# Packing the 64-row tail of the feed-forward dimension: one shared gate/up slot and a stacked high/low final down chunk

A Trainium2 kernel in raw Bass, reviewed for correctness before it was run.

## The reference

~~~python
import numpy as np
import jax
import jax.numpy as jnp
def _softmax(x, axis=-1):
    return jax.nn.softmax(x, axis=axis)
def _gelu(x):
    return jax.nn.gelu(x, approximate=True)
def _silu(x):
    return jax.nn.silu(x)
def _sigmoid(x):
    return jax.nn.sigmoid(x)
def _layernorm(x, axis=-1, eps=1e-05):
    m = jnp.mean(x, axis=axis, keepdims=True)
    v = jnp.var(x, axis=axis, keepdims=True)
    return (x - m) / jnp.sqrt(v + eps)
def _scatter_add(tgt, idx, src, axis=0):
    return tgt.at[idx].add(src)
def _segment_sum(src, seg, n):
    return jax.ops.segment_sum(src, seg, n)
kernel_name = 'mk_adaln_d1_jaxref_r4_f17831'
def setup_inputs(seed: int=0):
    np.random.seed(seed)
    _w = jnp.asarray
    def _L0_attn_setup():
        import jax, jax.numpy as jnp
        import numpy as np
        B, S, HIDDEN = (2, 512, 1024)
        TP = 2
        PART = HIDDEN // TP
        NUM_HEADS = 16 // TP
        HEAD_DIM = PART // NUM_HEADS
        MASKED_BIAS = -10000.0
        key = jax.random.key(seed)
        k_x, k_wq, k_bq, k_wo, k_bo = jax.random.split(key, 5)
        x = jax.random.normal(k_x, (B, S, HIDDEN), dtype=jnp.float32)
        w_qkv = jax.random.normal(k_wq, (3 * PART, HIDDEN), dtype=jnp.float32) * 0.02
        b_qkv = jax.random.normal(k_bq, (3 * PART,), dtype=jnp.float32) * 0.02
        w_o = jax.random.normal(k_wo, (HIDDEN, PART), dtype=jnp.float32) * 0.02
        b_o = jax.random.normal(k_bo, (HIDDEN,), dtype=jnp.float32) * 0.02
        return {'x': x, 'w_qkv': w_qkv, 'b_qkv': b_qkv, 'w_o': w_o, 'b_o': b_o}
    _L0_attn_in = _L0_attn_setup()
    def _L0_ffn_setup():
        import jax, jax.numpy as jnp
        import numpy as np
        D_MODEL = 1024
        D_FF = 2752
        key = jax.random.key(seed)
        k1, k2, k3, k4 = jax.random.split(key, 4)
        x = jax.random.normal(k1, (2, 512, D_MODEL), dtype=jnp.float32)
        W_gate = jax.random.normal(k2, (D_FF, D_MODEL), dtype=jnp.float32) * D_MODEL ** (-0.5)
        W_up = jax.random.normal(k3, (D_FF, D_MODEL), dtype=jnp.float32) * D_MODEL ** (-0.5)
        W_down = jax.random.normal(k4, (D_MODEL, D_FF), dtype=jnp.float32) * D_FF ** (-0.5)
        return {'x': x, 'W_gate': W_gate, 'W_up': W_up, 'W_down': W_down}
    _L0_ffn_in = _L0_ffn_setup()
    _L0_c = _w((lambda *s: np.random.randn(*s).astype(np.float32) * 0.05)(4, 1024))
    _L0_wmod = _w((lambda *s: np.random.randn(*s).astype(np.float32) * 0.05)(1024, 6 * 1024) * 1024 ** (-0.5))
    _d = {'L0_attn_x': _L0_attn_in['x'], 'L0_attn_w_qkv': _L0_attn_in['w_qkv'], 'L0_attn_b_qkv': _L0_attn_in['b_qkv'], 'L0_attn_w_o': _L0_attn_in['w_o'], 'L0_attn_b_o': _L0_attn_in['b_o'], 'L0_ffn_W_gate': _L0_ffn_in['W_gate'], 'L0_ffn_W_up': _L0_ffn_in['W_up'], 'L0_ffn_W_down': _L0_ffn_in['W_down'], 'L0_c': _L0_c, 'L0_wmod': _L0_wmod}
    _x0 = _d['L0_attn_x']
    _d['L0_attn_x'] = jax.random.normal(jax.random.fold_in(jax.random.key(seed), 1), (4, 512, 1024), dtype=_x0.dtype)
    del _x0
    return _d
def reference(L0_attn_x, L0_attn_w_qkv, L0_attn_b_qkv, L0_attn_w_o, L0_attn_b_o, L0_ffn_W_gate, L0_ffn_W_up, L0_ffn_W_down, L0_c, L0_wmod):
    def _L0_attn_ref(x, w_qkv, b_qkv, w_o, b_o):
        import jax, jax.numpy as jnp
        import numpy as np
        B, S, HIDDEN = (2, 512, 1024)
        TP = 2
        PART = HIDDEN // TP
        NUM_HEADS = 16 // TP
        HEAD_DIM = PART // NUM_HEADS
        MASKED_BIAS = -10000.0
        b, s, _ = x.shape
        qkv = x @ w_qkv.T + b_qkv
        q, k, v = jnp.split(qkv, 3, axis=-1)
        def to_heads(a):
            return a.reshape(b, s, NUM_HEADS, HEAD_DIM).transpose(0, 2, 1, 3)
        q, k, v = (to_heads(q), to_heads(k), to_heads(v))
        scores = jnp.einsum('bhfc,bhtc->bhft', k, q)
        causal = jnp.triu(jnp.ones((s, s), dtype=bool))
        scores = jnp.where(causal[None, None], scores, MASKED_BIAS)
        attn = jax.nn.softmax(scores, axis=-2)
        vals = jnp.einsum('bhft,bhfc->bhtc', attn, v)
        vals = vals.transpose(0, 2, 1, 3).reshape(b, s, PART)
        out = vals @ w_o.T + b_o
        return out
    def _L0_ffn_ref(x, W_gate, W_up, W_down):
        import jax, jax.numpy as jnp
        import numpy as np
        D_MODEL = 1024
        D_FF = 2752
        out_shape = x.shape[:-1] + (W_down.shape[0],)
        xf = x.reshape(-1, x.shape[-1])
        up = jnp.einsum('td,fd->tf', xf, W_up)
        gate = jax.nn.silu(jnp.einsum('td,fd->tf', xf, W_gate))
        h = gate * up
        y = jnp.einsum('tf,df->td', h, W_down)
        return y.reshape(out_shape)
    x = L0_attn_x
    mod = (_silu(L0_c) @ L0_wmod).reshape(L0_c.shape[0], 6, 1, -1)
    sa, ca, ga, sb, cb, gb = (mod[:, 0], mod[:, 1], mod[:, 2], mod[:, 3], mod[:, 4], mod[:, 5])
    ga = (2 * (ga >= 0) - 1) * jnp.maximum(jnp.abs(ga), 0.25)
    gb = (2 * (gb >= 0) - 1) * jnp.maximum(jnp.abs(gb), 0.25)
    h = _layernorm(x, axis=-1) * (1 + ca) + sa
    x = x + ga * _L0_attn_ref(h, L0_attn_w_qkv, L0_attn_b_qkv, L0_attn_w_o, L0_attn_b_o)
    h = _layernorm(x, axis=-1) * (1 + cb) + sb
    x = x + gb * _L0_ffn_ref(h, L0_ffn_W_gate, L0_ffn_W_up, L0_ffn_W_down)
    return x
_drawn_inputs = setup_inputs
def setup_inputs(seed=0):
    import zlib
    import numpy as np
    out = dict(_drawn_inputs(seed))
    spreads = {}
    factors = {'L0_attn_b_qkv': 8.0, 'L0_attn_b_o': 8.0}
    for name, (base, spread) in spreads.items():
        noise = np.random.default_rng([zlib.crc32(name.encode()), seed]).standard_normal(out[name].shape)
        drawn = base * np.exp(spread * noise) if base else spread * noise
        out[name] = jnp.asarray(drawn.astype(out[name].dtype))
    for name, factor in factors.items():
        out[name] = (out[name] * factor).astype(out[name].dtype)
    return out
~~~

## The kernel before

This version passed the check below.

Parts that the change does not touch are left out, as marked.

~~~python
from contextlib import ExitStack
import concourse.bass as bass
from concourse import mybir
F32 = mybir.dt.float32
F32R = mybir.dt.float32r
I32 = mybir.dt.int32
U32 = mybir.dt.uint32
ALU = mybir.AluOpType
ACT = mybir.ActivationFunctionType
AX = mybir.AxisListType
P = 128
B, S, D = 4, 512, 1024
PART = 512
HEADS, HD = 8, 64
PAIRS = HEADS // 2
F = 2752
FT = -(-F // P)
DK = D // P
TT = S // P
NEG = -10000.0
EPS = 1e-5
W = 1024
RAW, SPLIT, PRO_SPLIT = 4, 2, 4
GATE_SLOTS = 4
MOD_CHUNKS = 6 * D // 512
GATES = {4: (0, 0), 5: (0, 1), 10: (1, 0), 11: (1, 1)}
PRO = ([("mod", n) for n in range(4)] + [("t1", 0), ("mod", 4), ("t1", 1), ("t1", 2), ("mod", 5), ("t1", 3), ("mod", 6),
       ("q", 0), ("mod", 7), ("k", 0), ("mod", 8), ("v", 0), ("mod", 9), ("q", 1), ("mod", 10), ("k", 1), ("mod", 11)])
MOD_T = {1: (0,), 2: (1,), 3: (2, 3), 7: (6,), 8: (7,), 9: (8,), 10: (9,)}
PRO_SLOTS = []
# ... lines 31 to 35 left out
BODY_SLOTS = [("v", 1), ("q", 2), ("k", 2), ("v", 2), ("q", 3), ("k", 3), ("v", 3),
              ("q", 0), ("k", 0), ("v", 0), ("o", 0), ("o", 1), ("o", 2), ("o", 3), ("q", 1), ("k", 1)]
OWN = 7
NEXT = 3
LAST_SLOTS = BODY_SLOTS[:OWN] + BODY_SLOTS[OWN + NEXT:OWN + NEXT + 4]
FILLS = {0: [0], 1: [1], 2: [2, 3], 3: [4, 5], 4: [6], 7: [7], 8: [8], 9: [9]}
T1_STEPS = {5: (0, 1), 6: (2, 3)}
VT_STEPS, VS_STEPS = {1: 1, 3: 2, 5: 3}, {2: 1, 4: 2, 6: 3}
BASE_BODY = len(PRO_SLOTS)
BASE_LAST = BASE_BODY + (B - 1) * len(BODY_SLOTS)
BASE_MLP = BASE_LAST + len(LAST_SLOTS)
MLP_SLOTS = 3 * FT
assert len(BODY_SLOTS) % RAW == 0 and BASE_MLP % RAW == 0 and GATE_SLOTS == RAW and FT % 2 == 0
STRIP = {3: 0, 2: 512, 0: 896, 1: 1024}
STRIPS = 1280
KEYS = {0: 0, 3: 640, 1: 768, 2: 1152}
ZERO = 512
PT = 1408
TP_UNITS = [(0, [(i, 0) for i in range(4)]), (640, [(3, 3), (1, 1), (2, 1), (3, 1)]), (1152, [(2, 2), (3, 2)])]
DOWN_ORDER = (2, 3, 0, 1)
DOWN_UNITS = [(tt, dh) for tt in DOWN_ORDER for dh in range(2)]
FILL_BANK = {("v", 1): 6, ("q", 2): 7, ("k", 2): 6, ("v", 2): 7, ("q", 3): 6, ("k", 3): 7, ("v", 3): 6,
             ("q", 0): 7, ("k", 0): 6, ("v", 0): 7, ("q", 1): 6, ("k", 1): 7}
VT_BANK = {1: 6, 2: 6, 3: 6}
# ... lines 60 to 121 left out
PRO_AT, PRO_N, PRO_FULL = number(prologue_uses())
BODY_AT, BODY_N, BODY_FULL = number(stage_uses(True))
LAST_AT, LAST_N, LAST_FULL = number(stage_uses(False))
# ... lines 125 to 167 left out
def mlp_block(nc, x, c_t, w_mod, w_pairs, b_pairs, w_out, b_out, w_mlp, out):
    ctx = ExitStack()
    with ctx:
        attention_only = ExitStack()
        def sb(name, shape, dt=F32, where=ctx):
            return where.enter_context(nc.sbuf_tensor(name, shape, dt))
        def att(name, shape, dt=F32):
            return sb(name, shape, dt, attention_only)
        def sem(name):
            return ctx.enter_context(nc.semaphore(name))
        gate_rows = nc.dram_tensor("gate_rows", (2, B, D), F32, kind="Internal").ap()
        x1_dram = nc.dram_tensor("x1_dram", (B, P, TT, D), F32, kind="Internal").ap()
        h2_dram = nc.dram_tensor("h2_dram", (B, 2, P, DK, S), F32R, kind="Internal").ap()
# ... lines 181 to 249 left out
        ps = ctx.enter_context(nc.psum_tensor("ps", [P, 8, 512], F32))
# ... lines 251 to 291 left out
        def filled(engine, st, *label):
            how, value = st.filled(*label)
            engine.wait_ge({"w_used": w_used, "xn_used": xn_used}[how] if isinstance(how, str) else bank_full[how], value)
            return st.use(*label)[0]
        def made(engine, st, *label):
# ... lines 297 to 300 left out
        def _(sp):
            def load(n, static_n, src):
                if not isinstance(n, int) or n >= RAW:
                    sp.wait_ge(w_lo, n - RAW + 1)
                sp.dma_start(raw[:, static_n % RAW, :], src).then_inc(w_loaded[static_n % RAW], 16)
            def source(kind, i):
                return {"mod": w_mod, "o": w_out}[kind][i] if kind in ("mod", "o") else w_pairs[3 * i + "qkv".index(kind)]
            sp.dma_start(c_sb[:], c_t).then_inc(c_loaded, 16)
            sp.dma_start(bias[:], b_pairs).then_inc(bias_loaded, 16)
            for n, (kind, i) in enumerate(PRO_SLOTS):
                load(n, n, source(kind, i))
                if n == 3:
                    sp.dma_start(x_next[:], x[0].rearrange("(t p) d -> p t d", p=P)).then_inc(x0_loaded, 16)
                    sp.dma_start(bo_row[:], b_out.partition_broadcast(P)).then_inc(bo_loaded, 16)
            def store_h2(st, units):
                for u in units:
                    tt, kh = divmod(u, 2)
                    sp.wait_ge(t_lo, 2 * (st.x_t2 + tt) + kh + 1)
                    for hl, stage in ((0, vt_h), (1, vt_l)):
                        sp.dma_start(h2_dram[st.b][hl][:, 4 * kh:4 * kh + 4, P * tt:P * tt + P].bitcast(F32),
                                     stage[:, u % 4, :].rearrange("p (k t) -> p k t", k=4).bitcast(F32)
                                     ).then_inc(h2_stored[u % 4], 16)
            for j in range(RAW):
                load(BASE_BODY + j, BASE_BODY + j, source(*BODY_SLOTS[j]))
            with sp.Fori(0, B - 1) as b:
                st = Stage(b, True)
                for j in range(RAW, len(BODY_SLOTS) + RAW):
                    load(st.base + j, BASE_BODY + j, source(*BODY_SLOTS[j % len(BODY_SLOTS)]))
                store_h2(st, range(2 * TT))
            for j in range(RAW, len(LAST_SLOTS)):
                load(BASE_LAST + j, BASE_LAST + j, source(*LAST_SLOTS[j]))
            def load_gate(blk, i, r):
                sp.wait_ge(w_lo, BASE_MLP + MLP_SLOTS * blk + 4 * i + r - RAW + 1)
                sp.dma_start(raw[:, r, :], w_mlp[i * 4 + r]).then_inc(w_loaded[r], 16)
            def load_down(blk):
                with sp.Fori(0, FT // 2) as i:
                    for r in range(2):
                        n = BASE_MLP + MLP_SLOTS * blk + 2 * FT + 2 * i + r
                        sp.wait_ge(w_lo, n - 1)
                        sp.dma_start(raw_down[:, r, :], w_mlp[i * 2 + r + 2 * FT]).then_inc(down_loaded[r], 16)
            last = Stage(B - 1, False)
            for r in range(GATE_SLOTS):
                load_gate(0, 0, r)
            store_h2(last, (0, 1))
            load_gate(0, 1, 0)
            load_gate(0, 1, 1)
            store_h2(last, range(2, 2 * TT))
            load_gate(0, 1, 2)
            load_gate(0, 1, 3)
            with sp.Fori(2, FT // 2) as i:
                for r in range(GATE_SLOTS):
                    load_gate(0, i, r)
            sp.wait_ge(att_done, 4)
            load_down(0)
            with sp.Fori(1, B) as blk:
                with sp.Fori(0, FT // 2) as i:
                    for r in range(GATE_SLOTS):
                        load_gate(blk, i, r)
                load_down(blk)
        @block.gpsimd
        def _(pool):
            pool.sem_inc(stage_clear, 1)
            nc.gpsimd.memset(ident[:], 0.0).then_inc(pool_consts, 1)
            nc.gpsimd.memset(masked[:], 0.0).then_inc(pool_consts, 1)
            pool.wait_ge(pool_consts, 2)
            nc.gpsimd.affine_select(out=ident[:], in_=ident[:], compare_op=ALU.not_equal, fill=1.0, base=0,
                                    pattern=[[-1, P]], channel_multiplier=1).then_inc(consts, 1)
            nc.gpsimd.affine_select(out=masked[:], in_=masked[:], compare_op=ALU.is_ge, fill=1.0, base=0,
                                    pattern=[[-1, P]], channel_multiplier=1).then_inc(consts, 1)
            def t_unit_lo(u_count, dst, tmp, hi):
                pool.wait_ge(t_hi, u_count + 1)
                nc.gpsimd.tensor_tensor(dst, tmp, hi.bitcast(F32), ALU.subtract).then_inc(t_lo, 1)
            def weight_lo(n, static_n):
                pool.wait_ge(w_hi, n + 1)
                pool.wait_ge(w_lo, n)
                hi, lo = split_slot(static_n)
                nc.gpsimd.tensor_tensor(lo, raw[:, static_n % RAW, :], hi.bitcast(F32), ALU.subtract).then_inc(w_lo, 1)
            def t1_units(x0, tiles=range(TT)):
                for tt in tiles:
                    for kh in range(2):
# ... lines 381 to 384 left out
            for i, n in enumerate(sorted(GATES)):
                which, half = GATES[n]
                pool.wait_ge(gate_ready, i + 1)
                src = (gate_row if which == 0 else gate_row2)[:, half, :]
                pool.dma_start(gate_rows[which][:, 512 * half:512 * half + 512], src).then_inc(gate_stored, 16)
            pool.wait_ge(gate_stored, 64)
            def attention(st):
# ... lines 392 to 398 left out
                for s in range(10):
# ... lines 400 to 404 left out
                    if s == 1:
                        pool.wait_ge(bo_loaded, 16)
                        pool.wait_ge(ga_loaded, 16 * b + 16)
                        nc.gpsimd.tensor_tensor(bo_ga, bo_row[:], ga_row[:], ALU.mult).then_inc(x_biased, 1)
                        pool.wait_ge(xc_loaded, 16 * b + 16)
                        pool.wait_ge(x_biased, 5 * b + 1)
# ... lines 411 to 417 left out
                    if s == 5 and not st.next:
                        pool.wait_ge(w_used, BASE_LAST + OWN)
                        load_h2(0)
                pool.wait_ge(x1_ready, b + 1)
# ... lines 422 to 428 left out
            def load_h2(blk):
                pool.dma_start(ht_h[:], h2_dram[blk][0]).then_inc(ht_loaded, 16)
                pool.dma_start(ht_l[:], h2_dram[blk][1]).then_inc(ht_loaded, 16)
            with pool.Fori(0, B - 1) as b:
                attention(Stage(b, True))
            attention(Stage(B - 1, False))
            pool.sem_inc(att_done, 1)
            pool.wait_ge(att_done, 4)
            def mlp(blk, more):
                n0 = BASE_MLP + MLP_SLOTS * blk
                pool.dma_start(x1_sb[:], x1_dram[blk]).then_inc(mlp_loaded, 16)
                pool.dma_start(gb_row[:], gate_rows[1][blk].partition_broadcast(P)).then_inc(mlp_loaded, 16)
                if more:
                    pool.wait_ge(w_used, n0 + 2 * FT)
                    hold(pool, "pool")
                    load_h2(blk + 1)
                for u in range(2 * TT):
                    tt, dh = DOWN_UNITS[u]
                    xs = x1_sb[:, tt, 512 * dh:512 * dh + 512]
                    if u == 0:
                        pool.wait_ge(mlp_loaded, 32 * blk + 32)
                    pool.wait_ge(y_ready, 8 * blk + u + 1)
                    nc.gpsimd.tensor_tensor(xs, xs, y_sb[:, u % 4, :], ALU.add).then_inc(y_added, 1)
                    pool.wait_ge(y_added, 8 * blk + u + 1)
                    hold(pool, "pool")
                    pool.dma_start(out[blk][P * tt:P * tt + P, 512 * dh:512 * dh + 512], xs).then_inc(out_stored, 16)
                pool.wait_ge(out_stored, 128 * blk + 128)
                hold(pool, "pool")
            with pool.Fori(0, B - 1) as blk:
                mlp(blk, True)
            mlp(B - 1, False)
        @block.scalar
        def _(act_e):
            A, COPY = nc.scalar.activation, nc.scalar.copy
            def weight_hi(n, static_n):
                act_e.wait_ge(w_loaded[static_n % RAW], 16 * (n // RAW + 1) if isinstance(n, int)
                              else (16 * (static_n // RAW + 1) + (n - static_n) * (16 // RAW)))
                hi, _ = split_slot(static_n)
                depth = PRO_SPLIT if static_n < BASE_BODY else SPLIT
                if not isinstance(n, int) or n >= depth:
                    act_e.wait_ge(w_used, n - depth + 1)
                COPY(hi, raw[:, static_n % RAW, :]).then_inc(w_hi, 1)
            def t_units(st, name, x0, mod, picked, tiles=range(TT)):
                act_e.wait_ge(mod_picked, picked)
                if st is not pro:
# ... lines 474 to 501 left out
            def vt_evac(st, p):
                bank = filled(act_e, st, "vt", p)
                COPY(v_h[:, p % 2].rearrange("p t c -> p (t c)"), ps[:, bank, :]).then_inc(v_hi, 1)
            def vs_evac(st, p):
                bank = filled(act_e, st, "vs", p)
                COPY(v_tail_h[:, p % 2, :], ps[0:2 * TT, bank, 0:P]).then_inc(tail_hi, 1)
            def pv_evac(st, h):
                rows = slice(HD * (h % 2), HD * (h % 2) + HD)
                bank = filled(act_e, st, "pv", h)
                COPY(vt_h[rows, h // 2, :], ps[rows, bank, :]).then_inc(o_hi, 1)
            def tail_evac(st, h):
                bank = filled(act_e, st, "tail", h)
                COPY(tail_rows[:], ps[0:2 * TT, bank, :]).then_inc(bank_free[bank], 1)
            def tp_evac(st, h, u):
                bank = filled(act_e, st, "tp", h, u)
                o, blocks = TP_UNITS[u]
                n = P * len(blocks)
                COPY(pt_h[:, o:o + n], ps[:, bank, 0:n]).then_inc(pt_hi, 1)
            def softmax(st, h):
                g = 8 * st.b + h
# ... lines 522 to 529 left out
            EVAC = {"q": q_evac, "k": k_evac, "v": v_evac}
            act_e.sem_inc(scores_free, 1)
            act_e.wait_ge(c_loaded, 16)
            A(c_act[:], c_sb[:], ACT.Silu).then_inc(c_silu, 1)
            pro = Prologue()
            def pro_evac(kind, n):
                if kind == "mod":
                    bank = filled(act_e, pro, "mod", n)
                    if n >= 2:
                        made(act_e, pro, "mod", n - 2)
                    COPY(mod_lo[:, n % 2, :], ps[32:32 + B, bank, :]).then_inc(mod_lo_ready, 1)
                    if n == 9:
                        vt_evac(pro, 0)
# ... lines 543 to 554 left out
                    n += 1
                if idx:
                    pro_evac(*PRO[idx - 1])
            pro_evac(*PRO[-1])
            for n in (BASE_BODY, BASE_BODY + 1):
                weight_hi(n, n)
            act_e.wait_ge(gate_stored, 64)
            act_e.wait_ge(mod_picked, 1)
            def gate_hi(n, r, blk, i):
                act_e.wait_ge(w_loaded[r], 16 * (BASE_MLP // RAW + FT // 2 * blk + i + 1))
                COPY(gu_h[:, r, :], raw[:, r, :]).then_inc(w_hi, 1)
            def gate_hi_first(blk, used):
                act_e.wait_ge(w_used, used)
                for r in range(GATE_SLOTS):
                    gate_hi(BASE_MLP + MLP_SLOTS * blk + r, r, blk, 0)
            def attention(st):
                def fill_evac(j):
                    EVAC[BODY_SLOTS[j][0]](st, BODY_SLOTS[j][1])
                    weight_hi(st.base + j + 2, BASE_BODY + j + 2)
# ... lines 574 to 616 left out
                else:
                    t_units(st, "t2", st.x_t2, mod_b, 2 * st.b + 2, (0,))
                    first_tile(0)
                    t_units(st, "t2", st.x_t2, mod_b, 2 * st.b + 2, range(1, TT))
            def silu_tile(i, s, blk, first=False):
                n0 = BASE_MLP + MLP_SLOTS * blk
                act_e.wait_ge(w_used, n0 + 4 * i + 2 * s + 1)
                if not first:
                    act_e.wait_ge(act_ready, FT * blk + 2 * i + s - 1)
                A(silu[:, s, :], ps[:, 2 * s, :], ACT.Silu).then_inc(silu_ready, 1)
            def gate_tile(i, s, blk, first=False):
                silu_tile(i, s, blk, first)
                for r in (2 * s, 2 * s + 1):
                    n = BASE_MLP + MLP_SLOTS * blk + 4 * i + r
                    act_e.wait_ge(w_used, n + 1)
                    gate_hi(n + GATE_SLOTS, r, blk, i + 1)
            def first_tile(blk):
                gate_tile(0, 0, blk, True)
            with act_e.Fori(0, B - 1) as b:
                attention(Stage(b, True))
            attention(Stage(B - 1, False))
            act_e.sem_inc(att_done, 1)
            def down_hi(i, r, blk):
                n = BASE_MLP + MLP_SLOTS * blk + 2 * FT + 2 * i + r
                act_e.wait_ge(down_loaded[r], 16 * (FT // 2 * blk + i + 1))
                if not isinstance(i, int):
                    act_e.wait_ge(w_used, n - 1)
                COPY(w_h[:, r, :], raw_down[:, r, :]).then_inc(w_hi, 1)
            def act_hi(i, r, blk):
                act_e.wait_ge(act_ready, FT * blk + 2 * i + r + 1)
                COPY(a_h[:, r, :], act[:, bass.ds(2 * i + r, 1), :].rearrange("p a t -> p (a t)")).then_inc(a_hi, 1)
            def mlp(blk, more):
                n0 = BASE_MLP + MLP_SLOTS * blk
                gate_tile(0, 1, blk, True)
                with act_e.Fori(1, FT // 2 - 1) as i:
                    for s in range(2):
                        gate_tile(i, s, blk)
                for r in range(2):
                    act_e.wait_ge(att_done, 4)
                    act_hi(0, r, blk)
                for s in range(2):
                    silu_tile(FT // 2 - 1, s, blk)
                    down_hi(0, s, blk)
                with act_e.Fori(1, FT // 2) as i:
                    for r in range(2):
                        down_hi(i, r, blk)
                        act_hi(i, r, blk)
                if more:
                    gate_hi_first(blk + 1, n0 + 2 * FT)
                    first_tile(blk + 1)
            with act_e.Fori(0, B - 1) as blk:
                mlp(blk, True)
            mlp(B - 1, False)
        @block.vector
        def _(dve):
            V = nc.vector
            def weight_lo(n, static_n):
                dve.wait_ge(w_hi, n + 1)
                hi, lo = split_slot(static_n)
                V.tensor_tensor(lo, raw[:, static_n % RAW, :], hi.bitcast(F32), ALU.subtract).then_inc(w_lo, 1)
            def q_lo(st, p, ahead=0):
                bank, _ = st.use("q", p)
                dve.wait_ge(q_hi, st.pair(p, ahead) + 1)
                for hd in range(2):
                    rows, other = slice(64 * hd, 64 * hd + 64), slice(64 - 64 * hd, 128 - 64 * hd)
                    last = V.scalar_tensor_tensor(out=q_st[other, p % 2, hd, :], in0=ps[rows, bank, :],
                                                  scalar=bias[rows, 3 * p:3 * p + 1],
# ... lines 684 to 703 left out
            def vs_lo(st, p, ahead=0):
                bank, _ = st.use("vs", p)
                dve.wait_ge(tail_hi, st.pair(p, ahead) + 1)
                V.tensor_tensor(v_tail_l[:, p % 2, :], ps[0:2 * TT, bank, 0:P], v_tail_h[:, p % 2, :].bitcast(F32),
                                ALU.subtract).then_inc(bank_free[bank], 1)
            def pv_lo(st, h):
                bank, _ = st.use("pv", h)
# ... lines 711 to 721 left out
            def row_max(st, h):
# ... lines 723 to 732 left out
                V.drain()
                V.tensor_scalar(neg_m[:, par, 0:3], neg_m[:, par, 0:3], -NEG, None, ALU.min).then_inc(negm_ready, 1)
            def denominators(st, h):
                par, g = h % 4, 8 * st.b + h
# ... lines 737 to 751 left out
                V.drain()
                V.tensor_tensor(lo, tail_w[:], hi.bitcast(F32), ALU.subtract).then_inc(tail_ready, 1)
            def column_stats(xt, j, width):
                for tt in range(TT):
# ... lines 756 to 773 left out
            def normalise(xt, tt, count):
                if not isinstance(count, int) or count >= 2:
                    dve.wait_ge(xn_used, count - 1)
                V.tensor_scalar(xn[:, tt % 2, :], xt[:, tt, :], mv[:, tt, 0:1], rs[:, 1, tt:tt + 1],
                                ALU.subtract, ALU.mult).then_inc(xn_ready, 1)
            def pick(dst, first, b):
                src = mod_t[:, first:first + 2 * DK, b:b + 1] if isinstance(b, int) else \
                    mod_t[:, first:first + 2 * DK, bass.ds(b, 1)]
                V.tensor_copy(dst[:].unsqueeze(2), src).then_inc(mod_picked, 1)
            def t_units(st, name, xt, x0, tiles=range(TT)):
                staged, b = name == "t2", st.b
                for tt in tiles:
                    if 2 <= tt + 1 < TT:
                        normalise(xt, tt + 1, x0 + tt + 1)
                    for kh in range(2):
# ... lines 789 to 798 left out
                        if staged:
                            V.drain()
                            V.tensor_tensor(vt_l[:, u % 4, :], src, dst.bitcast(F32), ALU.subtract).then_inc(t_lo, 1)
            LO = {"q": q_lo, "k": k_lo}
            V.memset(behind[:].bitcast(F32), 0.0)
# ... lines 804 to 820 left out
            for half in range(2):
                V.tensor_tensor(c_st[half][:, :, 32:32 + B], c_act[:, 4 * half:4 * half + 4, :],
                                c_st[half][:, :, 0:B].bitcast(F32), ALU.subtract).then_inc(c_ready, 1)
            pro = Prologue()
            def mod_row_evac(n):
# ... lines 826 to 829 left out
                if n in GATES:
# ... lines 831 to 840 left out
                    V.scalar_tensor_tensor(out=(gate_row if which == 0 else gate_row2)[:, half, :], in0=gate_sgn,
                                           scalar=-1.0, in1=gate_abs, op0=ALU.add, op1=ALU.mult).then_inc(gate_ready, 1)
                    V.drain()
            def mod_t_evac(n):
                bank = filled(dve, pro, "mt", n)
                V.tensor_scalar(mod_t[:, 4 * n:4 * n + 4, :], ps[:, bank, 0:4 * B].rearrange("p (t b) -> p t b", t=4),
                                1.0 if n // 2 in (1, 4) else 0.0, None, ALU.add).then_inc(bank_free[bank], 1)
            def pro_evac(kind, n):
                if kind == "mod":
# ... lines 850 to 879 left out
            for n in (BASE_BODY, BASE_BODY + 1):
                weight_lo(n, n)
            def gate_lo(n, r):
                dve.wait_ge(w_hi, n + 1)
                V.tensor_tensor(gu_l[:, r, :], raw[:, r, :], gu_h[:, r, :].bitcast(F32), ALU.subtract).then_inc(w_lo, 1)
            def attention(st):
                b = st.b
# ... lines 887 to 932 left out
                for j in range(4):
# ... lines 934 to 942 left out
                    if j == 0:
                        dve.wait_ge(w_lo, st.base + o0 + 2)
                    if st.next or j < 2:
                        weight_lo(st.base + o0 + j + 2, BASE_BODY + o0 + j + 2)
# ... lines 947 to 965 left out
                else:
                    gate_lo(BASE_MLP + 2, 2)
                    gate_lo(BASE_MLP + 3, 3)
                    t_units(st, "t2", x_cur, st.x_t2, (0,))
                    gate_tile(0, 0, 0)
                    t_units(st, "t2", x_cur, st.x_t2, range(1, TT))
            def act_tile(i, s, blk):
                n0 = BASE_MLP + MLP_SLOTS * blk
                dve.wait_ge(silu_ready, FT * blk + 2 * i + s + 1)
                dve.wait_ge(w_used, n0 + 4 * i + 2 * s + 2)
                tile = act[:, 2 * i + s, :] if isinstance(i, int) else \
                    act[:, bass.ds(2 * i + s, 1), :].rearrange("p a t -> p (a t)")
                V.tensor_tensor(tile, ps[:, 2 * s + 1, :], silu[:, s, :], ALU.mult).then_inc(act_ready, 1)
            def gate_tile(i, s, blk):
                n = BASE_MLP + MLP_SLOTS * blk + 4 * i + GATE_SLOTS + 2 * s
                gate_lo(n, 2 * s)
                act_tile(i, s, blk)
                gate_lo(n + 1, 2 * s + 1)
            with dve.Fori(0, B - 1) as b:
                attention(Stage(b, True))
            attention(Stage(B - 1, False))
            V.drain().then_inc(att_done, 1)
            def down_lo(i, r, blk):
                dve.wait_ge(w_hi, BASE_MLP + MLP_SLOTS * blk + 2 * FT + 2 * i + r + 1)
                V.tensor_tensor(w_l[:, r, :], raw_down[:, r, :], w_h[:, r, :].bitcast(F32), ALU.subtract).then_inc(w_lo, 1)
            def act_lo(i, r, blk):
                dve.wait_ge(a_hi, FT * blk + 2 * i + r + 1)
                tile = act[:, 2 * i + r, :] if isinstance(i, int) else \
                    act[:, bass.ds(2 * i + r, 1), :].rearrange("p a t -> p (a t)")
                V.tensor_tensor(a_l[:, r, :], tile, a_h[:, r, :].bitcast(F32), ALU.subtract).then_inc(a_lo, 1)
            def mlp(blk, more):
                n0 = BASE_MLP + MLP_SLOTS * blk
                gate_tile(0, 1, blk)
                dve.wait_ge(att_done, 4)
                with dve.Fori(1, FT // 2 - 1) as i:
                    for s in range(2):
                        gate_tile(i, s, blk)
                for r in range(2):
                    act_lo(0, r, blk)
                for s in range(2):
                    down_lo(0, s, blk)
                    act_tile(FT // 2 - 1, s, blk)
                with dve.Fori(1, FT // 2) as i:
                    for r in range(2):
                        down_lo(i, r, blk)
                        act_lo(i, r, blk)
                if more:
                    for r in range(GATE_SLOTS):
                        gate_lo(n0 + MLP_SLOTS + r, r)
                dve.wait_ge(mlp_loaded, 32 * blk + 32)
                for u in range(2 * TT):
                    tt, dh = DOWN_UNITS[u]
                    if u < 7:
                        dve.wait_ge(down_full, 7 * blk + u + 1)
                    else:
                        dve.wait_ge(w_used, n0 + MLP_SLOTS)
                    if u >= 4:
                        dve.wait_ge(y_added, 8 * blk + u - 3)
                    V.tensor_tensor(y_sb[:, u % 4, :], ps[:, 2 * tt + dh, :], gb_row[:, 512 * dh:512 * dh + 512], ALU.mult
                                    ).then_inc(y_ready, 1)
                if more:
                    gate_tile(0, 0, blk + 1)
            with dve.Fori(0, B - 1) as blk:
                mlp(blk, True)
            mlp(B - 1, False)
        @block.tensor
        def _(pe):
            mm = nc.tensor.matmul
            def claim(st, *label):
# ... lines 1035 to 1037 left out
                return bank
            def three(out, a_h_, a_l_, b_h_, b_l_, first, last):
                mm(out, a_h_, b_h_, start=first, stop=False)
                mm(out, a_h_, b_l_, start=False, stop=False)
                return mm(out, a_l_, b_h_, start=False, stop=last)
            def slot(n, static_n):
                pe.wait_ge(w_lo, n + 1)
                return split_slot(static_n)
            def project(st, kind, p, n, static_n):
                bank = claim(st, kind, p)
                wh, wl = slot(n, static_n)
                for k in range(DK):
                    c = slice(P * k, P * k + P)
                    last = three(ps[:, bank, :], wh[:, c], wl[:, c], ht_h[:, k, :], ht_l[:, k, :], k == 0, k == DK - 1)
                last.then_inc(w_used, 1)
            def modulation(n, n0):
                bank = claim(pro, "mod", n)
                for q in range(4):
                    wh, wl = slot(n0 + q, n0 + q)
                    for kk in range(2):
# ... lines 1058 to 1060 left out
                        last = mm(ps[:, bank, :], c_st[k // 4][:, k % 4, :], wl[:, c], start=False, stop=(k == DK - 1))
                    last.then_inc(w_used, 1)
            def mod_transpose(n):
                bank = claim(pro, "mt", n)
# ... lines 1065 to 1068 left out
                last.then_inc(bank_full[bank], 1)
            def t_units(st, name, x0, tiles=range(TT)):
                for tt in tiles:
                    pe.wait_ge(xn_ready, x0 + tt + 1)
# ... lines 1073 to 1120 left out
            def head_values(st, h):
# ... lines 1122 to 1133 left out
                mm(ps[:, bank, :], v_tail_h[:, p % 2, :], tail_rows[:], start=False, stop=False)
                mm(ps[:, bank, :], v_tail_l[:, p % 2, :], tail_rows[:], start=False, stop=True).then_inc(bank_full[bank], 1)
            def tail_transpose(st, h):
                bank = claim(st, "tail", h)
# ... lines 1138 to 1142 left out
            def out_projection(st, j, n, static_n):
# ... lines 1144 to 1146 left out
                for half in range(2):
                    bank = claim(st, "o", j, half)
                    for t in range(2):
                        tt = 2 * half + t
                        for p in range(PAIRS):
                            c = slice(256 * p, 256 * p + 256)
                            last = three(ps[:, bank, 256 * t:256 * t + 256], vt_h[:, p, P * tt:P * tt + P],
                                         vt_l[:, p, P * tt:P * tt + P], wh[:, c], wl[:, c], p == 0, p == PAIRS - 1)
                    last.then_inc(w_used if half else bank_full[bank], 1)
            pe.wait_ge(c_ready, 2)
            pe.wait_ge(consts, 3)
# ... lines 1158 to 1229 left out
            def bank_total(bank):
                return PRO_N.get(bank, 0) + (B - 1) * BODY_N.get(bank, 0) + LAST_N.get(bank, 0)
            def gate_slot(n, r):
                pe.wait_ge(w_lo, n + 1)
                for k in range(DK):
                    c = slice(P * k, P * k + P)
                    last = three(ps[:, r, :], gu_h[:, r, c], gu_l[:, r, c], ht_h[:, k, :], ht_l[:, k, :],
                                 k == 0, k == DK - 1)
                last.then_inc(w_used, 1)
            with pe.Fori(0, B - 1) as b:
                attention(Stage(b, True))
            attention(Stage(B - 1, False))
            for bank in (4, 5, 6, 7):
                pe.wait_ge(bank_free[bank], bank_total(bank))
            pe.sem_inc(att_done, 1)
            def down_chunk(n, r, k_count, first, last_chunk):
                pe.wait_ge(w_lo, n + 1)
                pe.wait_ge(a_lo, k_count + 1)
                wh, wl = w_h[:, r, :], w_l[:, r, :]
                for tt in DOWN_ORDER:
                    if first and tt < 2:
                        pe.wait_ge(act_ready, k_count + FT - 1 + tt)
                    c = slice(P * tt, P * tt + P)
                    banks = (ps[:, 2 * tt, :], ps[:, 2 * tt + 1, :])
                    d = (slice(0, 512), slice(512, 1024))
                    for dh in range(2):
                        mm(banks[dh], a_h[:, r, c], wh[:, d[dh]], start=first, stop=False)
                        mm(banks[dh], a_h[:, r, c], wl[:, d[dh]], start=False, stop=False)
                    for dh in range(2):
                        last = mm(banks[dh], a_l[:, r, c], wh[:, d[dh]], start=False, stop=last_chunk)
                        if last_chunk and (tt, dh) != (1, 1):
                            last.then_inc(down_full, 1)
                last.then_inc(w_used, 1)
            def mlp(blk, more):
                n0 = BASE_MLP + MLP_SLOTS * blk
                with pe.Fori(1, FT // 2) as i:
                    for s in range(2):
                        tile = FT * blk + 2 * i + s
                        pe.wait_ge(silu_ready, tile - 1)
                        gate_slot(n0 + 4 * i + 2 * s, 2 * s)
                        pe.wait_ge(act_ready, tile - 1)
                        gate_slot(n0 + 4 * i + 2 * s + 1, 2 * s + 1)
                nd = n0 + 2 * FT
                down_chunk(nd, 0, FT * blk, True, False)
                down_chunk(nd + 1, 1, FT * blk + 1, False, False)
                with pe.Fori(1, FT // 2 - 1) as i:
                    for r in range(2):
                        down_chunk(nd + 2 * i + r, r, FT * blk + 2 * i + r, False, False)
                down_chunk(nd + FT - 2, 0, FT * blk + FT - 2, False, False)
                down_chunk(nd + FT - 1, 1, FT * blk + FT - 1, False, True)
                if more:
                    pe.wait_ge(ht_loaded, 32 * blk + 64)
                    for r in range(GATE_SLOTS):
                        pe.wait_ge(y_ready, 8 * blk + DOWN_UNITS.index(divmod(r, 2)) + 1)
                        gate_slot(n0 + MLP_SLOTS + r, r)
            with pe.Fori(0, B - 1) as blk:
                mlp(blk, True)
            mlp(B - 1, False)
def kernel(**inputs):
    import numpy as np
    import concourse.bacc as bacc
    from concourse.bass_utils import run_bass_kernel_spmd as run
    g = {k: np.asarray(v) for k, v in inputs.items()}
    pad = FT * P - F
    gate, up = (np.pad(g[n], ((0, pad), (0, 0))).reshape(FT, P, DK, P).transpose(0, 3, 2, 1)
                for n in ("L0_ffn_W_gate", "L0_ffn_W_up"))
    gate_up = np.stack([gate, up], axis=1).reshape(2 * FT, P, W)
    down = np.pad(g["L0_ffn_W_down"], ((0, 0), (0, pad))).T.reshape(FT, P, D)
    arrays = {
        "x_in": g["L0_attn_x"],
        "c_in": g["L0_c"].T.reshape(DK, P, B).transpose(1, 0, 2),
        "w_mod": g["L0_wmod"].reshape(4, 2, P, MOD_CHUNKS, 512).transpose(3, 0, 2, 1, 4).reshape(4 * MOD_CHUNKS, P, W),
        "w_pairs": g["L0_attn_w_qkv"].reshape(3, PAIRS, P, DK, P).transpose(1, 0, 4, 3, 2).reshape(3 * PAIRS, P, W),
        "b_pairs": g["L0_attn_b_qkv"].reshape(3, PAIRS, P).transpose(2, 1, 0).reshape(P, 3 * PAIRS),
        "w_o": g["L0_attn_w_o"].reshape(4, 256, PAIRS, P).transpose(0, 3, 2, 1).reshape(4, P, W),
        "b_o": g["L0_attn_b_o"],
        "w_mlp": np.concatenate([gate_up, down], axis=0),
    }
    arrays = {k: np.ascontiguousarray(v) for k, v in arrays.items()}
    nc = bacc.Bacc("TRN2", target_bir_lowering=False, num_devices=1)
    args = [nc.dram_tensor(k, a.shape, F32, kind="ExternalInput").ap() for k, a in arrays.items()]
    y = nc.dram_tensor("y_out", (B, S, D), F32, kind="ExternalOutput").ap()
# ... lines 1312 to 1315 left out
~~~

## The change

The feed-forward width 2752 is 21 full tiles of 128 plus 64 rows, and the earlier version padded the last tile with zeros. Here the last 64 gate rows and the last 64 up rows share one weight slot, so each block has 43 gate/up slots instead of 44. For the last down chunk the activation's high part sits on partitions 64–127 and its low part on 0–63, against down weights repeated on both halves. Two matmuls per output unit then replace three.

~~~diff
--- before.py
+++ after.py
@@ -43,9 +43,12 @@
 VT_STEPS, VS_STEPS = {1: 1, 3: 2, 5: 3}, {2: 1, 4: 2, 6: 3}
 BASE_BODY = len(PRO_SLOTS)
 BASE_LAST = BASE_BODY + (B - 1) * len(BODY_SLOTS)
 BASE_MLP = BASE_LAST + len(LAST_SLOTS)
-MLP_SLOTS = 3 * FT
+HALF = P // 2
+GU_SLOTS = 2 * FT - 1
+MLP_SLOTS = GU_SLOTS + FT
+assert F == (FT - 1) * P + HALF
 assert len(BODY_SLOTS) % RAW == 0 and BASE_MLP % RAW == 0 and GATE_SLOTS == RAW and FT % 2 == 0
 STRIP = {3: 0, 2: 512, 0: 896, 1: 1024}
 STRIPS = 1280
 KEYS = {0: 0, 3: 640, 1: 768, 2: 1152}
@@ -334,11 +337,11 @@
                 sp.dma_start(raw[:, r, :], w_mlp[i * 4 + r]).then_inc(w_loaded[r], 16)
             def load_down(blk):
                 with sp.Fori(0, FT // 2) as i:
                     for r in range(2):
-                        n = BASE_MLP + MLP_SLOTS * blk + 2 * FT + 2 * i + r
+                        n = BASE_MLP + MLP_SLOTS * blk + GU_SLOTS + 2 * i + r
                         sp.wait_ge(w_lo, n - 1)
-                        sp.dma_start(raw_down[:, r, :], w_mlp[i * 2 + r + 2 * FT]).then_inc(down_loaded[r], 16)
+                        sp.dma_start(raw_down[:, r, :], w_mlp[i * 2 + r + GU_SLOTS]).then_inc(down_loaded[r], 16)
             last = Stage(B - 1, False)
             for r in range(GATE_SLOTS):
                 load_gate(0, 0, r)
             store_h2(last, (0, 1))
@@ -346,17 +349,21 @@
             load_gate(0, 1, 1)
             store_h2(last, range(2, 2 * TT))
             load_gate(0, 1, 2)
             load_gate(0, 1, 3)
-            with sp.Fori(2, FT // 2) as i:
+            with sp.Fori(2, FT // 2 - 1) as i:
                 for r in range(GATE_SLOTS):
                     load_gate(0, i, r)
+            for r in range(3):
+                load_gate(0, FT // 2 - 1, r)
             sp.wait_ge(att_done, 4)
             load_down(0)
             with sp.Fori(1, B) as blk:
-                with sp.Fori(0, FT // 2) as i:
+                with sp.Fori(0, FT // 2 - 1) as i:
                     for r in range(GATE_SLOTS):
                         load_gate(blk, i, r)
+                for r in range(3):
+                    load_gate(blk, FT // 2 - 1, r)
                 load_down(blk)
         @block.gpsimd
         def _(pool):
             pool.sem_inc(stage_clear, 1)
@@ -438,9 +445,9 @@
                 n0 = BASE_MLP + MLP_SLOTS * blk
                 pool.dma_start(x1_sb[:], x1_dram[blk]).then_inc(mlp_loaded, 16)
                 pool.dma_start(gb_row[:], gate_rows[1][blk].partition_broadcast(P)).then_inc(mlp_loaded, 16)
                 if more:
-                    pool.wait_ge(w_used, n0 + 2 * FT)
+                    pool.wait_ge(w_used, n0 + GU_SLOTS)
                     hold(pool, "pool")
                     load_h2(blk + 1)
                 for u in range(2 * TT):
                     tt, dh = DOWN_UNITS[u]
@@ -560,9 +567,10 @@
                 weight_hi(n, n)
             act_e.wait_ge(gate_stored, 64)
             act_e.wait_ge(mod_picked, 1)
             def gate_hi(n, r, blk, i):
-                act_e.wait_ge(w_loaded[r], 16 * (BASE_MLP // RAW + FT // 2 * blk + i + 1))
+                per_block = FT // 2 - (r == 3)
+                act_e.wait_ge(w_loaded[r], 16 * (BASE_MLP // RAW + per_block * blk + i + 1))
                 COPY(gu_h[:, r, :], raw[:, r, :]).then_inc(w_hi, 1)
             def gate_hi_first(blk, used):
                 act_e.wait_ge(w_used, used)
                 for r in range(GATE_SLOTS):
@@ -623,11 +631,11 @@
                 act_e.wait_ge(w_used, n0 + 4 * i + 2 * s + 1)
                 if not first:
                     act_e.wait_ge(act_ready, FT * blk + 2 * i + s - 1)
                 A(silu[:, s, :], ps[:, 2 * s, :], ACT.Silu).then_inc(silu_ready, 1)
-            def gate_tile(i, s, blk, first=False):
+            def gate_tile(i, s, blk, first=False, slots=2):
                 silu_tile(i, s, blk, first)
-                for r in (2 * s, 2 * s + 1):
+                for r in range(2 * s, 2 * s + slots):
                     n = BASE_MLP + MLP_SLOTS * blk + 4 * i + r
                     act_e.wait_ge(w_used, n + 1)
                     gate_hi(n + GATE_SLOTS, r, blk, i + 1)
             def first_tile(blk):
@@ -636,34 +644,44 @@
                 attention(Stage(b, True))
             attention(Stage(B - 1, False))
             act_e.sem_inc(att_done, 1)
             def down_hi(i, r, blk):
-                n = BASE_MLP + MLP_SLOTS * blk + 2 * FT + 2 * i + r
+                n = BASE_MLP + MLP_SLOTS * blk + GU_SLOTS + 2 * i + r
                 act_e.wait_ge(down_loaded[r], 16 * (FT // 2 * blk + i + 1))
-                if not isinstance(i, int):
+                if not (isinstance(i, int) and i == 0):
                     act_e.wait_ge(w_used, n - 1)
                 COPY(w_h[:, r, :], raw_down[:, r, :]).then_inc(w_hi, 1)
             def act_hi(i, r, blk):
                 act_e.wait_ge(act_ready, FT * blk + 2 * i + r + 1)
                 COPY(a_h[:, r, :], act[:, bass.ds(2 * i + r, 1), :].rearrange("p a t -> p (a t)")).then_inc(a_hi, 1)
             def mlp(blk, more):
                 n0 = BASE_MLP + MLP_SLOTS * blk
                 gate_tile(0, 1, blk, True)
-                with act_e.Fori(1, FT // 2 - 1) as i:
+                with act_e.Fori(1, FT // 2 - 2) as i:
                     for s in range(2):
                         gate_tile(i, s, blk)
+                gate_tile(FT // 2 - 2, 0, blk)
+                gate_tile(FT // 2 - 2, 1, blk, slots=1)
                 for r in range(2):
                     act_e.wait_ge(att_done, 4)
                     act_hi(0, r, blk)
-                for s in range(2):
-                    silu_tile(FT // 2 - 1, s, blk)
-                    down_hi(0, s, blk)
-                with act_e.Fori(1, FT // 2) as i:
+                silu_tile(FT // 2 - 1, 0, blk)
+                down_hi(0, 0, blk)
+                act_e.wait_ge(w_used, n0 + GU_SLOTS)
+                act_e.wait_ge(act_ready, FT * blk + FT - 2)
+                A(silu[HALF:P, 1, :], ps[0:HALF, 2, :], ACT.Silu).then_inc(silu_ready, 1)
+                down_hi(0, 1, blk)
+                with act_e.Fori(1, FT // 2 - 1) as i:
                     for r in range(2):
                         down_hi(i, r, blk)
                         act_hi(i, r, blk)
+                down_hi(FT // 2 - 1, 0, blk)
+                act_hi(FT // 2 - 1, 0, blk)
+                down_hi(FT // 2 - 1, 1, blk)
+                act_e.wait_ge(act_ready, FT * blk + FT)
+                COPY(a_h[HALF:P, 1, :], act[HALF:P, FT - 1, :]).then_inc(a_hi, 1)
                 if more:
-                    gate_hi_first(blk + 1, n0 + 2 * FT)
+                    gate_hi_first(blk + 1, n0 + GU_SLOTS)
                     first_tile(blk + 1)
             with act_e.Fori(0, B - 1) as blk:
                 mlp(blk, True)
             mlp(B - 1, False)
@@ -975,19 +993,20 @@
                 dve.wait_ge(w_used, n0 + 4 * i + 2 * s + 2)
                 tile = act[:, 2 * i + s, :] if isinstance(i, int) else \
                     act[:, bass.ds(2 * i + s, 1), :].rearrange("p a t -> p (a t)")
                 V.tensor_tensor(tile, ps[:, 2 * s + 1, :], silu[:, s, :], ALU.mult).then_inc(act_ready, 1)
-            def gate_tile(i, s, blk):
+            def gate_tile(i, s, blk, slots=2):
                 n = BASE_MLP + MLP_SLOTS * blk + 4 * i + GATE_SLOTS + 2 * s
                 gate_lo(n, 2 * s)
                 act_tile(i, s, blk)
-                gate_lo(n + 1, 2 * s + 1)
+                if slots == 2:
+                    gate_lo(n + 1, 2 * s + 1)
             with dve.Fori(0, B - 1) as b:
                 attention(Stage(b, True))
             attention(Stage(B - 1, False))
             V.drain().then_inc(att_done, 1)
             def down_lo(i, r, blk):
-                dve.wait_ge(w_hi, BASE_MLP + MLP_SLOTS * blk + 2 * FT + 2 * i + r + 1)
+                dve.wait_ge(w_hi, BASE_MLP + MLP_SLOTS * blk + GU_SLOTS + 2 * i + r + 1)
                 V.tensor_tensor(w_l[:, r, :], raw_down[:, r, :], w_h[:, r, :].bitcast(F32), ALU.subtract).then_inc(w_lo, 1)
             def act_lo(i, r, blk):
                 dve.wait_ge(a_hi, FT * blk + 2 * i + r + 1)
                 tile = act[:, 2 * i + r, :] if isinstance(i, int) else \
@@ -996,20 +1015,30 @@
             def mlp(blk, more):
                 n0 = BASE_MLP + MLP_SLOTS * blk
                 gate_tile(0, 1, blk)
                 dve.wait_ge(att_done, 4)
-                with dve.Fori(1, FT // 2 - 1) as i:
+                with dve.Fori(1, FT // 2 - 2) as i:
                     for s in range(2):
                         gate_tile(i, s, blk)
+                gate_tile(FT // 2 - 2, 0, blk)
+                gate_tile(FT // 2 - 2, 1, blk, slots=1)
                 for r in range(2):
                     act_lo(0, r, blk)
-                for s in range(2):
-                    down_lo(0, s, blk)
-                    act_tile(FT // 2 - 1, s, blk)
-                with dve.Fori(1, FT // 2) as i:
+                down_lo(0, 0, blk)
+                act_tile(FT // 2 - 1, 0, blk)
+                dve.wait_ge(silu_ready, FT * blk + FT)
+                V.tensor_tensor(act[HALF:P, FT - 1, :], ps[HALF:P, 2, :], silu[HALF:P, 1, :], ALU.mult).then_inc(act_ready, 1)
+                down_lo(0, 1, blk)
+                with dve.Fori(1, FT // 2 - 1) as i:
                     for r in range(2):
                         down_lo(i, r, blk)
                         act_lo(i, r, blk)
+                down_lo(FT // 2 - 1, 0, blk)
+                act_lo(FT // 2 - 1, 0, blk)
+                down_lo(FT // 2 - 1, 1, blk)
+                dve.wait_ge(a_hi, FT * blk + FT)
+                V.tensor_tensor(a_h[0:HALF, 1, :], act[HALF:P, FT - 1, :], a_h[HALF:P, 1, :].bitcast(F32), ALU.subtract
+                                ).then_inc(a_lo, 1)
                 if more:
                     for r in range(GATE_SLOTS):
                         gate_lo(n0 + MLP_SLOTS + r, r)
                 dve.wait_ge(mlp_loaded, 32 * blk + 32)
@@ -1241,9 +1270,17 @@
             attention(Stage(B - 1, False))
             for bank in (4, 5, 6, 7):
                 pe.wait_ge(bank_free[bank], bank_total(bank))
             pe.sem_inc(att_done, 1)
-            def down_chunk(n, r, k_count, first, last_chunk):
+            def down_half_chunk(n, r, k_count):
+                pe.wait_ge(w_lo, n + 1)
+                pe.wait_ge(a_lo, k_count + 1)
+                for tt, dh in DOWN_UNITS:
+                    out, c, d = ps[:, 2 * tt + dh, :], slice(P * tt, P * tt + P), slice(512 * dh, 512 * dh + 512)
+                    mm(out, a_h[:, r, c], w_h[:, r, d], start=False, stop=False)
+                    last = mm(out, a_h[:, r, c], w_l[:, r, d], start=False, stop=True)
+                    last.then_inc(w_used if (tt, dh) == DOWN_UNITS[-1] else down_full, 1)
+            def down_chunk(n, r, k_count, first):
                 pe.wait_ge(w_lo, n + 1)
                 pe.wait_ge(a_lo, k_count + 1)
                 wh, wl = w_h[:, r, :], w_l[:, r, :]
                 for tt in DOWN_ORDER:
@@ -1255,29 +1292,33 @@
                     for dh in range(2):
                         mm(banks[dh], a_h[:, r, c], wh[:, d[dh]], start=first, stop=False)
                         mm(banks[dh], a_h[:, r, c], wl[:, d[dh]], start=False, stop=False)
                     for dh in range(2):
-                        last = mm(banks[dh], a_l[:, r, c], wh[:, d[dh]], start=False, stop=last_chunk)
-                        if last_chunk and (tt, dh) != (1, 1):
-                            last.then_inc(down_full, 1)
+                        last = mm(banks[dh], a_l[:, r, c], wh[:, d[dh]], start=False, stop=False)
                 last.then_inc(w_used, 1)
             def mlp(blk, more):
                 n0 = BASE_MLP + MLP_SLOTS * blk
-                with pe.Fori(1, FT // 2) as i:
+                with pe.Fori(1, FT // 2 - 1) as i:
                     for s in range(2):
                         tile = FT * blk + 2 * i + s
                         pe.wait_ge(silu_ready, tile - 1)
                         gate_slot(n0 + 4 * i + 2 * s, 2 * s)
                         pe.wait_ge(act_ready, tile - 1)
                         gate_slot(n0 + 4 * i + 2 * s + 1, 2 * s + 1)
-                nd = n0 + 2 * FT
-                down_chunk(nd, 0, FT * blk, True, False)
-                down_chunk(nd + 1, 1, FT * blk + 1, False, False)
+                nd = n0 + GU_SLOTS
+                pe.wait_ge(silu_ready, FT * blk + FT - 3)
+                gate_slot(n0 + 2 * FT - 4, 0)
+                pe.wait_ge(act_ready, FT * blk + FT - 3)
+                gate_slot(n0 + 2 * FT - 3, 1)
+                pe.wait_ge(silu_ready, FT * blk + FT - 2)
+                gate_slot(n0 + 2 * FT - 2, 2)
+                down_chunk(nd, 0, FT * blk, True)
+                down_chunk(nd + 1, 1, FT * blk + 1, False)
                 with pe.Fori(1, FT // 2 - 1) as i:
                     for r in range(2):
-                        down_chunk(nd + 2 * i + r, r, FT * blk + 2 * i + r, False, False)
-                down_chunk(nd + FT - 2, 0, FT * blk + FT - 2, False, False)
-                down_chunk(nd + FT - 1, 1, FT * blk + FT - 1, False, True)
+                        down_chunk(nd + 2 * i + r, r, FT * blk + 2 * i + r, False)
+                down_chunk(nd + FT - 2, 0, FT * blk + FT - 2, False)
+                down_half_chunk(nd + FT - 1, 1, FT * blk + FT - 1)
                 if more:
                     pe.wait_ge(ht_loaded, 32 * blk + 64)
                     for r in range(GATE_SLOTS):
                         pe.wait_ge(y_ready, 8 * blk + DOWN_UNITS.index(divmod(r, 2)) + 1)
@@ -1289,13 +1330,15 @@
     import numpy as np
     import concourse.bacc as bacc
     from concourse.bass_utils import run_bass_kernel_spmd as run
     g = {k: np.asarray(v) for k, v in inputs.items()}
-    pad = FT * P - F
-    gate, up = (np.pad(g[n], ((0, pad), (0, 0))).reshape(FT, P, DK, P).transpose(0, 3, 2, 1)
-                for n in ("L0_ffn_W_gate", "L0_ffn_W_up"))
-    gate_up = np.stack([gate, up], axis=1).reshape(2 * FT, P, W)
-    down = np.pad(g["L0_ffn_W_down"], ((0, 0), (0, pad))).T.reshape(FT, P, D)
+    full = F // P * P
+    gate, up = g["L0_ffn_W_gate"], g["L0_ffn_W_up"]
+    tiles = np.stack([w[:full].reshape(FT - 1, P, D) for w in (gate, up)], axis=1).reshape(2 * FT - 2, P, D)
+    half = np.concatenate([gate[full:], up[full:]])[None]
+    gate_up = np.concatenate([tiles, half]).reshape(GU_SLOTS, P, DK, P).transpose(0, 3, 2, 1).reshape(GU_SLOTS, P, W)
+    down_t = g["L0_ffn_W_down"].T
+    down = np.concatenate([down_t, down_t[full:]]).reshape(FT, P, D)
     arrays = {
         "x_in": g["L0_attn_x"],
         "c_in": g["L0_c"].T.reshape(DK, P, B).transpose(1, 0, 2),
         "w_mod": g["L0_wmod"].reshape(4, 2, P, MOD_CHUNKS, 512).transpose(3, 0, 2, 1, 4).reshape(4 * MOD_CHUNKS, P, W),
~~~

## The check

The check is the build for the chip, then a run in the instruction-level simulator with its race detector on. The run must end, and the outputs must be finite and agree with the reference within bounds. The ways it can end:

A. it passes
B. a data race: two accesses to the same memory (SBUF, PSUM or DRAM) that nothing orders, a PSUM bank conflict among them
C. a semaphore race: a wait that different increments can meet, or an increment or clear that is not ordered with a wait and can change what the wait sees
D. deadlock or hang: instructions wait on each other for ever, whether the build finds the cycle, the simulator stops, or the run times out
E. NaN or inf turns up in an output or on the way
F. wrong values: finite, but they differ from the reference by more than the check allows
G. a read of memory that was never written or still holds another tile's data, or an access out of bounds
H. the build refuses the kernel: no space, an operand or instruction that the hardware rules do not allow, or a check of the builder such as low-precision accumulation
I. the chip stops the program with an error

## The review, before the run

Constants: `FT` = 22, `GU_SLOTS` = 43, `MLP_SLOTS` = 65. Call a block's slots 0–64; the down slots start at 43.

**Final activation chunk (`a_h[:, 1, :]`), the highest risk.** Two engines now write this buffer.
- PE last read it in chunk 19. `down_hi(FT // 2 - 1, 1, blk)` has n = nd+21 and waits for `w_used` ≥ nd+20, which is chunk 19 finished. The guard became `isinstance(i, int) and i == 0`, so the static trip i = 10 keeps this wait. Under the old guard it would have been lost.
- ACT's COPY into `a_h[HALF:P, 1, :]` follows that wait and `act_ready` ≥ 22.
- DVE writes `a_h[0:HALF, 1, :]` after `a_hi` ≥ 22, so it is behind chunk 19 as well.
- PE waits for `a_lo` ≥ 22, which covers both writers.
- In the next block, ACT passes `w_used` for a new gate slot before touching `a_h`.

**PSUM bank 2.**
- PE writes slot 42 after `silu_ready` ≥ 20, when tile 19's gate has been read.
- ACT reads partitions 0–63 after `w_used` ≥ n0+43. DVE reads 64–127 after `silu_ready` ≥ 22, so the two reads are ordered.
- `down_chunk` enters banks 0–1 at `act_ready` ≥ 21 and banks 2–3 at ≥ 22. Bank 3's last reader is tile 19, already covered.

**`silu[:, 1]`.** ACT waits for `act_ready` ≥ 20 before the half write. The next block's `first=True` write skips its wait, but ACT has already passed `act_ready` ≥ 22 before the final COPY.

**Counts per block.**
- Gate hi/lo: slots 0–39, then 40, 41, and 42 through `slots=1`, giving 43.
- `act_ready` and `silu_ready`: 2 + 16 + 2 + 1 + 1 = 22.
- `a_hi` and `a_lo`: 2 + 18 + 1 + 1 = 22.
- `w_used`: 43 + 21 + 1 = 65. `down_full`: 7, in `DOWN_UNITS` order, ending at (1,1) as DVE expects.
- Loads: raw slots 0–2 get 11 and slot 3 gets 10. `per_block = FT // 2 - (r == 3)` matches for every blk. `down_loaded[r]` gets 11.

**Slot reuse.**
- `load_gate` for i = 10 waits for `w_lo` ≥ 37+r, so slot 36+r is consumed. At the next block its wait lies beyond the last gate use of each raw slot.
- `load_down` waits n−1, so slot n−2 is consumed.
- `gate_hi_first` and Pool's `load_h2` wait for n0+43, after the last gate slot.

**Deadlock.**
- The first down load needs `w_lo` ≥ 42, which `gate_lo` of slot 41 supplies.
- `down_hi(0, 0)` needs slot 40 done. The half SiLU needs slot 42, whose hi, lo and bank waits are met by tile 19 or earlier work.
- DVE's order (down 0, act 20, half act, down 1) is compatible with ACT's (SiLU 20, down 0, half SiLU, down 1). Chunk 0's `act_ready` waits need nothing from chunk 0.
- The tail order is the same on both engines.

**Layouts.**
- `tiles` interleaves gate and up as 2·tile+which, giving 42 slots. `half` has gate rows on 0–63 and up rows on 64–127.
- Shifting the SiLU output to 64–127 lines it up with the up rows.
- `down_t` plus its last 64 rows is 2816 = 22·128 rows, so both halves of the final chunk hold rows 2688–2751.

**Uninitialised reads.** `act[0:HALF, FT-1, :]` is no longer written, and no remaining read touches it. All 128 partitions of `a_h[:, 1]` are written before PE reads them.

**Operand rules.** The subtraction's two SBUF inputs both start at partition 64, as the Trainium skill's VectorE page (Two Vector instructions with no wait between them) requires. Output partition shifts have precedent in `q_lo` (64) and `mod_lo` (32 to 0). Both halves are written as float32r.

**Numerics.** The two matmuls give (hi+lo)·wh + (hi+lo)·wl, which adds the lo·wl term. The first chunk's `start` and the half chunk's `stop=True` bracket each bank.

The place that deserves the least trust is the cross-engine, partition-shifted build of `a_h[:, 1, :]`. Its ordering holds only through a chain of semaphores, but every link is present.

A 91%, B 3%, C 1%, D 1.5%, E 0.5%, F 1%, G 0.5%, H 1%, I 0.5%.

Forecast: A.

## The result

The version passed the check.

## Why

The pass means the orderings and values the check looks at held. The chain behind it can be read from the code, with `FT` = 22, `GU_SLOTS` = 43 and `MLP_SLOTS` = 65. The slips below were not run.

**The stacked chunk `a_h[:, 1, :]`.** ACT writes partitions 64–127, DVE writes 0–63 and PE reads all 128.
- PE's earlier reader is chunk 19. In `down_hi(FT // 2 - 1, 1, blk)`, n is nd+21, so `act_e.wait_ge(w_used, n - 1)` asks for nd+20, which means chunk 19 is finished.
- ACT's COPY follows that wait in ACT's order.
- DVE has no wait of its own on PE there. `dve.wait_ge(a_hi, FT * blk + FT)` puts it behind the COPY, and so behind chunk 19.
- PE waits for `a_lo` ≥ 22, which DVE raises last. That covers both writers.

The new guard `if not (isinstance(i, int) and i == 0):` carries this. Trip 10 is now a Python integer. The old guard, `if not isinstance(i, int):`, would have skipped the wait and let ACT overwrite `w_h` and `a_h` while PE could still be reading them.

**Load counts.** Raw slots 0–2 receive 11 gate loads per block and slot 3 receives 10. `per_block = FT // 2 - (r == 3)` follows that. With 11 for slot 3 the kernel would have hung at block 1's slot 3.
- SP's `load_gate(1, 1, 3)` waits for `w_lo` ≥ BASE_MLP+69, the low part of that block's slot 3.
- That low part needs ACT's high part, whose wait would ask for the very load SP is holding back.

**Bank 2.** Slot 42 puts gate rows on partitions 0–63 and up rows on 64–127.
- PE writes it after `silu_ready` ≥ 20, once tile 19's gate has been read.
- ACT reads after `w_used` ≥ n0+43. DVE has no `w_used` wait here. It is ordered behind PE through ACT's wait and `silu_ready` ≥ 22.
- Chunk 0 reaches banks 2 and 3 only at `act_ready` ≥ 22, the half product.

**Counts.** ACT and DVE each make 2 + 16 + 2 + 1 + 1 = 22 activation steps. Gate splits end at slot 42: `gate_tile(FT // 2 - 2, 1, blk, slots=1)` stops both engines after it. `w_used` rises 43 + 21 + 1 = 65 times and `down_full` seven times, in `DOWN_UNITS` order. One extra or missing step on a semaphore would have put that semaphore out of step with its thresholds in the next block.

**Values.** The subtraction reads `act[HALF:P, FT - 1, :]`, the half that was written. In the printed code the other half is neither written nor read in this version. `down = np.concatenate([down_t, down_t[full:]])` repeats rows 2688–2751, so low and high parts meet the same weights. The two matmuls give (hi + lo)·wh + (hi + lo)·wl. The repeated half lies on partitions 64–127, where the high part sits, so zeros there would have dropped the high part of the last 64 rows.

**What is not settled.** No variant with a link removed was run, so nothing shows which waits are strictly needed. No error figure or timing is shown. Some helpers are left out, so their share of the ordering rests on the pass.

## On a chip

No run on a chip is shown, so the speed, the real timing and the float32r rounding there are open. The subtraction's two SBUF inputs both start at partition 64, so by the Trainium skill's VectorE page (Two Vector instructions with no wait between them) it is not an instruction that can begin that page's hang. The partition shifts on ACT and DVE have precedents in this kernel's code (`mod_lo` and `q_lo`), which are not evidence from a chip.

## The review in hindsight

The forecast was right. The deciding step was the trace of `a_h[:, 1, :]`: the review put numbers into `w_used` ≥ nd+20, noticed that trip i = 10 had become static, and saw that "Under the old guard it would have been lost." It then followed the order through ACT to DVE and on to PE. The count of 11 loads for raw slots 0–2 and 10 for slot 3, matched to `per_block`, closed the place where a wrong load count would have hung the kernel at block 1's slot 3.

One step was thin. For bank 2 the review ordered ACT's read against DVE's read, but did not say what orders DVE's read after PE's write. The new DVE code drops the `w_used` wait that `act_tile` has. The order comes only through ACT's `act_e.wait_ge(w_used, n0 + GU_SLOTS)` and `silu_ready`. The conclusion was still correct.

## What to carry to other kernels

When a loop's last trip is peeled into static code, check every guard that tells trips apart by type, such as `isinstance(i, int)`: the peeled trip may lose a wait that the loop form had. When one slot of a ring is dropped from each round, recount the loads per ring position over at least two rounds, because a wrong per-round count may first show in the second. When two engines fill one operand, follow the release from its last reader to each writer, and check that the consumer's wait covers both writers: a wait on one covers the other if that one is ordered behind it.
